# A change to a kernel

A Trainium2 kernel in raw Bass. Each change is traced through the code before it is run; then its result is given, and at the end why.

## The kernel

This version passes the check below. Parts that the changes do not touch are left out, as marked.

~~~python
from contextlib import ExitStack
import numpy as np
import concourse.bass as bass
from concourse import mybir
F32 = mybir.dt.float32
F32R = mybir.dt.float32r
BF16 = mybir.dt.bfloat16
U32 = mybir.dt.uint32
ALU = mybir.AluOpType
ACT = mybir.ActivationFunctionType
AX = mybir.AxisListType.X
RMAX = bass.bass_isa.ReduceOp.max
P = 128
B, T, C = 2, 512, 512
NT = B * T // P
TB = T // P
KC = C // P
H0, HD0, AK = 32, 16, 10
GH = P // HD0
# ... lines 20 to 27 left out
UNITS = E1 + SI // MI
TRI = TB * (TB + 1) // 2
class Stage:
    used = []
    def __init__(self, nc, ctx, name):
        self.nc, self.ctx, self.name = nc, ctx, name
    @classmethod
    def recycle(cls, nc):
        nc.clear_and_free_semaphores(cls.used)
        cls.used = []
        nc.all_engine_barrier()
    def sb(self, name, shape, dt=F32):
        return self.ctx.enter_context(self.nc.sbuf_tensor(f"{self.name}_{name}", shape, dt))
    def ps(self, name, shape, dt=F32):
        return self.ctx.enter_context(self.nc.psum_tensor(f"{self.name}_{name}", shape, dt))
# ... lines 43 to 48 stand in the diff
def peeled(eng, n, body):
    body(0)
    with eng.Fori(1, n - 1) as i:
        body(i)
    body(n - 1)
def three_passes(pe, out, w_hi, w_lo, m_hi, m_lo, first, last):
    pe.matmul(out, w_hi, m_hi, start=first, stop=False)
    pe.matmul(out, w_hi, m_lo, start=False, stop=False)
    return pe.matmul(out, w_lo, m_hi, start=False, stop=last)
def spread(ap, shape):
    return ap.unsqueeze(len(shape) - 1).broadcast_to(shape)
def load_stage(nc, env, dram):
    with ExitStack() as ctx:
        s = Stage(nc, ctx, "load")
        loaded = s.sem("loaded")
        with nc.Block() as block:
            @block.sync
            def _(sp):
                sp.dma_start(env["ident"][:, :], dram["ident"]).then_inc(loaded, 16)
                sp.dma_start(env["x"][:, :, :], dram["x"].rearrange("(t p) c -> p t c", p=P)).then_inc(loaded, 16)
                sp.wait_ge(loaded, 32)
def layernorm_stage(nc, env, name):
    x, xhi, xlo, ident = env["x"], env["xhi"], env["xlo"], env["ident"]
    with ExitStack() as ctx:
# ... lines 73 to 77 left out
        turned = [s.ps(f"turned{n}", [P, 512]) for n in range(8)]
# ... lines 79 to 81 left out
        banks = [(h, k) for h in range(B) for k in range(KC)]
        with nc.Block() as block:
            @block.vector
            def _(dve):
# ... lines 86 to 103 left out
                for t in range(NT):
                    dve.tensor_scalar(xn[:, t, :], x[:, t, :], mv[:, t, 0:1], rc[:, t:t + 1],
                                      ALU.subtract, ALU.mult).then_inc(xn_ready, 1)
                for n, (h, k) in enumerate(banks):
                    dve.wait_ge(hi_ready, n + 1)
                    dve.tensor_tensor(xlo[:, k, h * T:(h + 1) * T], turned[n][:, :], xhi[:, k, h * T:(h + 1) * T],
                                      ALU.subtract).then_inc(lo_ready, 1)
            @block.scalar
            def _(act):
                act.wait_ge(var_ready, 1)
                act.activation(sd[:, :], ve[:, :], ACT.Sqrt).then_inc(std_ready, 1)
                for n, (h, k) in enumerate(banks):
                    act.wait_ge(turned_ready, n + 1)
                    act.activation(xhi[:, k, h * T:(h + 1) * T], turned[n][:, :], ACT.Copy).then_inc(hi_ready, 1)
            @block.tensor
            def _(pe):
                for n, (h, k) in enumerate(banks):
                    pe.wait_ge(xn_ready, TB * (h + 1))
                    for t in range(TB):
                        last = pe.transpose(turned[n][:, t * P:(t + 1) * P], xn[:, h * TB + t, k * P:(k + 1) * P],
                                            ident[:, :])
                    last.then_inc(turned_ready, 1)
def lime_ffn_stage(nc, env, dram, name):
    x, xhi, xlo, ident = env["x"], env["xhi"], env["xlo"], env["ident"]
    with ExitStack() as ctx:
# ... lines 129 to 142 left out
        bank = [s.ps(f"bank{n}", [P, 512]) for n in range(8)]
# ... lines 144 to 147 left out
        logit_ready, exp_ready, gap_ready, sig_ready = (s.sem(n) for n in ("logit_ready", "exp_ready", "gap_ready", "sig_ready"))
# ... lines 149 to 152 left out
        with nc.Block() as block:
# ... lines 154 to 162 left out
            def _(pe):
# ... lines 164 to 192 left out
                for t in range(NT):
                    last = pe.transpose(bank[t // 4][0:RANK, t % 4 * P:(t % 4 + 1) * P], zp[:, t, :], ident[:, :])
# ... lines 195 to 202 left out
            def _(act):
                act.wait_ge(w_loaded, 16)
                act.wait_ge(al_copied, 1)
                act.activation(whi[:, :, :], w[:, :, :], ACT.Copy).then_inc(whi_ready, 1)
                act.wait_ge(logit_ready, 1)
                act.activation(ex[:, :, :], lg[:, :, :], ACT.Exp).then_inc(exp_ready, 1)
# ... lines 209 to 215 left out
            def _(dve):
# ... lines 217 to 225 left out
                dve.tensor_tensor(wlo[:, :, :], w[:, :, :], whi[:, :, :], ALU.subtract).then_inc(wlo_ready, 1)
# ... lines 227 to 247 left out
                dve.tensor_reduce(peak[:, :], signed[:, :, :], AX, ALU.max).then_inc(peak_ready, 1)
# ... lines 249 to 257 left out
                routed(dve.tensor_reduce(r1[:, :], lg[:, :, :], AX, ALU.max))
                dve.tensor_tensor(lg[:, :, :], lg[:, :, :], spread(r1[:, :], [P, NT, E0]), ALU.subtract).then_inc(logit_ready, 1)
                dve.wait_ge(exp_ready, 1)
                routed(dve.tensor_reduce(r2[:, :], ex[:, :, :], AX, ALU.add))
# ... lines 262 to 267 left out
                dve.tensor_tensor(lh[:, :, :], pr[:, :, :], spread(top[:, :, 1], [P, NT, E0]), ALU.subtract).then_inc(gap_ready, 1)
# ... lines 269 to 272 left out
                routed(dve.tensor_reduce(r1[:, :], mk[:, :, :], AX, ALU.add))
# ... lines 274 to 289 left out
def moe_stage(nc, env, dram, name):
    x, xhi, xlo, ident = env["x"], env["xhi"], env["xlo"], env["ident"]
    NC = KC * 2 * MI + C
    with ExitStack() as ctx:
# ... lines 294 to 303 left out
        gate = [s.ps(f"gate{n}", [P, T]) for n in range(2)]
        up = [s.ps(f"up{n}", [P, T]) for n in range(2)]
        down = [s.ps(f"down{n}", [P, C]) for n in range(TB)]
# ... lines 307 to 319 left out
        with nc.Block() as block:
# ... lines 321 to 361 left out
            def _(act):
                def split_hi(slot, n, downs):
                    wait(act, loaded[slot], 16 * n + 16)
                    wait(act, down_ready, downs)
                    act.activation(whi[slot][:, :], raw[slot][:, :], ACT.Copy).then_inc(whi_ready[slot], 1)
                def body(i):
                    last = isinstance(i, int) and i == last_pair
                    for j, (slot, half) in enumerate(STEPS):
# ... lines 370 to 374 left out
                        act.activation(ahi[half][:, :], prod[half][:, :], ACT.Copy).then_inc(ahi_ready, 1)
# ... lines 376 to 382 left out
            def _(pool):
                def split_lo(slot, n):
                    wait(pool, whi_ready[slot], n + 1)
                    pool.tensor_tensor(wlo[slot][:, :], raw[slot][:, :], whi[slot][:, :], ALU.subtract).then_inc(wlo_ready[slot], 1)
# ... lines 387 to 390 left out
            def _(dve):
                def body(i):
# ... lines 393 to 401 left out
                    for j, (slot, half) in enumerate(STEPS):
# ... lines 403 to 407 left out
                        dve.tensor_tensor(alo[half][:, :], prod[half][:, :], ahi[half][:, :], ALU.subtract).then_inc(alo_ready, 1)
# ... lines 409 to 412 left out
def router_stage(nc, env, dram, name, comb):
    xhi, xlo, ident = env["xhi"], env["xlo"], env["ident"]
    with ExitStack() as ctx:
# ... lines 416 to 423 left out
        top, at, atf = s.sb("top", [P, NT, 8]), s.sb("at", [P, NT, 8], U32), s.sb("atf", [P, NT, 8])
        wtop = s.sb("wtop", [P, NT, 2])
        lt = [s.ps(f"lt{n}", [P, 512]) for n in range(2)]
        lp = s.ps("lp", [P, NT, E1])
        loaded, zeroed, ghi_ready, glo_ready = (s.sem(n) for n in ("loaded", "zeroed", "ghi_ready", "glo_ready"))
        lt_ready, lt_copied, lp_ready = s.sem("lt_ready"), s.sem("lt_copied"), s.sem("lp_ready")
        route, logit_ready, exp_ready = s.sem("route"), s.sem("logit_ready"), s.sem("exp_ready")
        with nc.Block() as block:
# ... lines 432 to 437 left out
            def _(pe):
# ... lines 439 to 447 left out
                for t in range(NT):
                    last = pe.transpose(lp[:, t, :], lgt[:, t * P:(t + 1) * P], ident[0:E1, 0:E1])
                last.then_inc(lp_ready, 1)
            @block.scalar
            def _(act):
                act.wait_ge(loaded, 32)
                act.activation(ghi[:, :, :], gw[:, :, :], ACT.Copy).then_inc(ghi_ready, 1)
                act.wait_ge(logit_ready, 1)
                act.activation(ex[:, :, :], lg[:, :, :], ACT.Exp).then_inc(exp_ready, 1)
            @block.vector
            def _(dve):
# ... lines 459 to 466 left out
                dve.tensor_tensor(glo[:, :, :], gw[:, :, :], ghi[:, :, :], ALU.subtract).then_inc(glo_ready, 1)
# ... lines 468 to 471 left out
                routed(dve.tensor_reduce(mx[:, :], lp[:, :, :], AX, ALU.max))
                dve.tensor_tensor(lg[:, :, :], lp[:, :, :], spread(mx[:, :], [P, NT, E1]), ALU.subtract).then_inc(logit_ready, 1)
                dve.wait_ge(exp_ready, 1)
                routed(dve.tensor_reduce(sm[:, :], ex[:, :, :], AX, ALU.add))
# ... lines 476 to 481 left out
                for t in range(NT):
                    dve.max_index(at[:, t, :], top[:, t, :], pr[:, t, :]).then_inc(route, 1)
                step[0] += NT
                dve.wait_ge(route, step[0])
                routed(dve.tensor_copy(atf[:, :, :], at[:, :, :]))
# ... lines 487 to 495 left out
def gqa_stage(nc, env, dram, name):
    x, xhi, xlo, ident = env["x"], env["xhi"], env["xlo"], env["ident"]
    SCALE = float(D1) ** -0.5
    NU = B * G1
    with ExitStack() as ctx:
# ... lines 501 to 510 left out
        prob = [s.sb(f"prob{n}", [P, TB, T]) for n in range(2)]
        nmax, rsum, rinv = s.sb("nmax", [P, 2 * TB]), s.sb("rsum", [P, 2 * TB]), s.sb("rinv", [P, 2 * TB])
        pthi, ptlo = s.sb("pthi", [P, TB, T], F32R), s.sb("ptlo", [P, TB, T], F32R)
        ohi, olo = s.sb("ohi", [P, NU, T], F32R), s.sb("olo", [P, NU, T], F32R)
        work = [s.ps(f"work{n}", [P, 512]) for n in range(2)]
        score = [s.ps(f"score{n}", [P, T]) for n in range(2)]
        turned = [s.ps(f"turned{n}", [P, 512]) for n in range(2)]
        outp = [s.ps(f"outp{n}", [P, T]) for n in range(2)]
# ... lines 519 to 524 left out
        score_ready, nmax_ready, exp_ready = s.sem("score_ready"), s.sem("nmax_ready"), s.sem("exp_ready")
# ... lines 526 to 534 left out
        with nc.Block() as block:
# ... lines 536 to 544 left out
            def _(pe):
                def body(g):
# ... lines 547 to 563 left out
                    def scores(u, t):
# ... lines 565 to 567 left out
                        wait(pe, exp_ready, QT * g + max(n - 1, 0))
                        three_passes(pe, score[t % 2][:, :], col(qhi[u % 2], t), col(qlo[u % 2], t),
                                     khi[:, b * T:(b + 1) * T], klo[:, b * T:(b + 1) * T], True, True).then_inc(score_ready, 1)
                    def turn(u, t):
                        n = 4 * u + t
                        wait(pe, norm_ready, QT * g + n + 1)
                        wait(pe, ptlo_ready, QT * g + max(n - 1, 0))
                        for k in range(TB):
                            last = pe.transpose(col(turned[t % 2], k), prob[u % 2][:, t, k * P:(k + 1) * P], ident[:, :])
                        last.then_inc(turned_ready, 1)
# ... lines 578 to 603 left out
                    for half in range(2):
                        claim(half, VT_USE)
                        for t in range(TB):
                            last = pe.transpose(col(work[half], t), col(vt, half * TB + t), ident[:, :])
# ... lines 608 to 611 left out
                    for u in range(NU):
                        for t in range(TB):
# ... lines 614 to 616 left out
                            if u >= 1:
                                turn(u - 1, t)
# ... lines 619 to 621 left out
                    for t in range(TB):
                        turn(NU - 1, t)
# ... lines 624 to 627 left out
            def _(act):
                def split_hi(k, n):
                    wait(act, loaded[k], 16 * n + 16)
                    act.activation(whi[k][:, :], raw[k][:, :], ACT.Copy).then_inc(whi_ready[k], 1)
                def body(g):
                    last = isinstance(g, int) and g == LAST
                    def work_split(bank, use, out, scale=1.0):
                        wait(act, work_ready[bank], USES * g + use + 1)
                        act.activation(out, work[bank][:, :], ACT.Copy, scale=scale).then_inc(work_hi[bank], 1)
                    def q_split(u):
                        work_split(u % 2, Q_USE + u // 2, qhi[u % 2][:, :], SCALE)
                    def out_split(u):
                        wait(act, out_ready, NU * g + u + 1)
                        act.activation(ohi[:, u, :], outp[u % 2][:, :], ACT.Copy).then_inc(ohi_ready, 1)
                    def turned_split(u, t):
                        wait(act, turned_ready, QT * g + 4 * u + t + 1)
                        act.activation(pthi[:, :, t * P:(t + 1) * P], turned[t % 2][:, :].rearrange("p (k q) -> p k q", k=TB),
                                       ACT.Copy).then_inc(pthi_ready, 1)
                    for half in range(2):
                        work_split(half, K_USE, col(khi, half, T))
                    for half in range(2):
                        wait(act, work_ready[half], USES * g + V_USE + 1)
                        act.activation(col(vt, half, T), work[half][:, :], ACT.Copy).then_inc(work_free[half], 1)
# ... lines 651 to 653 left out
                    for u in range(NU):
                        for t in range(TB):
                            n, slot = 4 * u + t, u % 2 * TB + t
                            wait(act, nmax_ready, QT * g + n + 1)
                            act.activation(prob[u % 2][:, t, :], score[t % 2][:, :], ACT.Exp, bias=nmax[:, slot:slot + 1],
                                           accum_out=rsum[:, slot:slot + 1]).then_inc(exp_ready, 1)
                            if u >= 1:
                                turned_split(u - 1, t)
# ... lines 662 to 671 left out
                    for t in range(TB):
                        turned_split(NU - 1, t)
# ... lines 674 to 678 left out
            def _(pool):
                def split_lo(k, n, piece=0, pieces=1):
                    wait(pool, whi_ready[k], n + 1)
                    w = parts[k] // pieces
                    pool.tensor_tensor(col(wlo[k], piece, w), col(raw[k], piece, w), col(whi[k], piece, w),
                                       ALU.subtract).then_inc(wlo_ready[k], 1)
                def body(g):
                    last = isinstance(g, int) and g == LAST
                    for u in range(NU):
                        for t in range(TB):
                            slot = u % 2 * TB + t
                            wait(pool, rinv_ready, QT * g + 4 * u + t + 1)
                            pool.tensor_tensor(prob[u % 2][:, t, :], prob[u % 2][:, t, :],
# ... lines 692 to 702 left out
            def _(dve):
                def body(g):
                    def work_split(bank, his, hi, lo):
                        wait(dve, work_hi[bank], HIS * g + his + 1)
                        dve.tensor_tensor(lo, work[bank][:, :], hi, ALU.subtract).then_inc(work_free[bank], 1)
                    def q_split(u):
                        bank = u % 2
                        wait(dve, work_hi[bank], HIS * g + 2 + u // 2 + 1)
                        dve.scalar_tensor_tensor(out=qlo[bank][:, :], in0=work[bank][:, :], scalar=SCALE, in1=qhi[bank][:, :],
                                                 op0=ALU.mult, op1=ALU.subtract).then_inc(work_free[bank], 1)
                    def turned_split(u, t):
                        wait(dve, pthi_ready, QT * g + 4 * u + t + 1)
                        dve.tensor_tensor(ptlo[:, :, t * P:(t + 1) * P], turned[t % 2][:, :].rearrange("p (k q) -> p k q", k=TB),
                                          pthi[:, :, t * P:(t + 1) * P], ALU.subtract).then_inc(ptlo_ready, 1)
                    def out_split(u):
                        wait(dve, ohi_ready, NU * g + u + 1)
                        dve.tensor_tensor(olo[:, u, :], outp[u % 2][:, :], ohi[:, u, :], ALU.subtract).then_inc(olo_ready, 1)
# ... lines 720 to 729 left out
                    def row_max(u, t):
                        slot = u % 2 * TB + t
                        wait(dve, score_ready, QT * g + 4 * u + t + 1)
                        dve.tensor_reduce(nmax[:, slot:slot + 1], score[t % 2][:, :], AX, ALU.max, negate=True).then_inc(nmax_ready, 1)
                    for u in range(NU):
                        row_max(u, 0)
                        for t in range(TB):
# ... lines 737 to 739 left out
                            if u >= 1:
                                turned_split(u - 1, t)
                            wait(dve, exp_ready, QT * g + n + 1)
# ... lines 743 to 748 left out
                    for t in range(TB):
                        turned_split(NU - 1, t)
# ... lines 751 to 761 left out
def qkv_block(nc, env, dram, name, q, k, v, ak, av):
    xhi, xlo = env["xhi"], env["xlo"]
    with ExitStack() as ctx:
# ... lines 765 to 772 left out
        rot = [s.ps(f"rot{n}", [P, C]) for n in range(4)]
        plain = [s.ps(f"plain{n}", [P, C]) for n in range(2)]
        loaded, pre_loaded = [s.sem(f"loaded{n}") for n in range(3)], s.sem("pre_loaded")
        whi_ready, wlo_ready, pre_hi_ready, pre_lo_ready = (s.sem(n) for n in ("whi_ready", "wlo_ready", "pre_hi_ready", "pre_lo_ready"))
        rot_ready, turned, summed = s.sem("rot_ready"), s.sem("turned"), s.sem("summed")
# ... lines 778 to 782 left out
        with nc.Block() as block:
# ... lines 784 to 792 left out
            def _(pe):
                rots = plains = 0
                for c in range(3):
# ... lines 796 to 799 left out
                    for t in range(NT + (c > 0)):
# ... lines 801 to 805 left out
                        if c < 2 and not adapter:
                            out, ready = rot[rots % 4][:, :], rot_ready
                            if rots >= 4:
                                pe.wait_ge(turned, 3 * (rots - 3))
# ... lines 810 to 821 left out
            def _(act):
                def split(c, wait):
                    act.wait_ge(loaded[c], 16)
                    wait()
                    act.activation(whi[c % 2][:, :, :], raw[c % 2][:, :, :], ACT.Copy).then_inc(whi_ready, 1)
# ... lines 827 to 829 left out
                act.activation(pre_hi[:, :, :], pre[:, :, :], ACT.Copy).then_inc(pre_hi_ready, 1)
                split(2, lambda: act.wait_ge(rot_ready, NT))
                act.wait_ge(plain_ready, 1)
                act.activation(ak[:, :, :], plain[0][0:GH * AK, :].rearrange("p (g f) -> p g f", f=P), ACT.Copy).then_inc(plain_taken, 1)
                for t in range(NT):
                    act.wait_ge(plain_ready, t + 2)
                    act.activation(place(v, t), plain[(t + 1) % 2][:, :].rearrange("p (g f) -> p g f", f=P), ACT.Copy).then_inc(plain_taken, 1)
                act.wait_ge(plain_ready, NT + 2)
                act.activation(av[:, :, :], plain[(NT + 1) % 2][0:GH * AK, :].rearrange("p (g f) -> p g f", f=P), ACT.Copy)
            @block.gpsimd
            def _(pool):
                for n in range(2 * NT):
                    dst, t = (q, k)[n // NT], n % NT
                    pool.wait_ge(turned, 3 * (n + 1))
# ... lines 844 to 846 left out
            def _(dve):
                def split(c):
                    dve.wait_ge(whi_ready, c + 1)
                    dve.tensor_tensor(wlo[c % 2][:, :, :], raw[c % 2][:, :, :], whi[c % 2][:, :, :], ALU.subtract).then_inc(wlo_ready, 1)
# ... lines 851 to 853 left out
                dve.tensor_tensor(pre_lo[:, :, :], pre[:, :, :], pre_hi[:, :, :], ALU.subtract).then_inc(pre_lo_ready, 1)
                for n in range(2 * NT):
# ... lines 856 to 864 left out
                    dve.tensor_tensor(tc[n % 2][:, :, :], bank, cos, ALU.mult).then_inc(turned, 1)
                    dve.tensor_tensor(ts[n % 2][:, :, 0:half], bank[:, :, half:HD0], sin[:, :, 0:half], ALU.mult).then_inc(turned, 1)
                    dve.tensor_tensor(ts[n % 2][:, :, half:HD0], bank[:, :, 0:half], sin[:, :, half:HD0], ALU.mult).then_inc(turned, 1)
def heads_block(nc, env, dram, name, q, k, v, ak, av):
    xhi, xlo, ident = env["xhi"], env["xlo"], env["ident"]
# ... lines 870 to 876 left out
    with ExitStack() as ctx:
        s = Stage(nc, ctx, name)
        qe, ke = (s.sb(n, [P, TB * GH, 4, HD0], F32R) for n in ("qe", "ke"))
        ake = s.sb("ake", [GH * AK, GH, 4, HD0], F32R)
        qt, kt = (s.sb(n, [P, PAIRS, T], F32R) for n in ("qt", "kt"))
        akt = s.sb("akt", [P, PAIRS, 2 * AK], F32R)
        vzh, vzl = (s.sb(n, [P, (TB - 1) * GH * P + GH * SLOT], F32R) for n in ("vzh", "vzl"))
        avh, avl = s.sb("avh", [GH * AK, P], F32R), s.sb("avl", [GH * AK, P], F32R)
        prob = [s.sb(f"prob{n}", [P, TRI * P]) for n in range(2)]
        pth = [s.sb(f"pth{n}", [P, (TRI + 1) * P], F32R) for n in range(2)]
        ptl = [s.sb(f"ptl{n}", [P, (TRI + 1) * P], F32R) for n in range(2)]
        nmax, rsum, rinv = (s.sb(n, [P, 2 * TB]) for n in ("nmax", "rsum", "rinv"))
        NAG = TB * GH
        amax, asum, ainv, ginv = (s.sb(n, [P, NAG]) for n in ("amax", "asum", "ainv", "ginv"))
        asub, aprob = (s.sb(n, [P, NAG, AK]) for n in ("asub", "aprob"))
# ... lines 892 to 902 stand in the diff
        vz_hi, vz_lo, av_step = s.sem("vz_hi"), s.sem("vz_lo"), s.sem("av_step")
        turned_ready = s.sem("turned_ready")
        pair_copied = [s.sem("q_copied"), s.sem("k_copied")]
        small_ready, akt_ready = s.sem("small_ready"), s.sem("akt_ready")
        score_ready, nmax_ready, exp_ready, rinv_ready, norm_ready = (s.sem(n) for n in ("score_ready", "nmax_ready", "exp_ready", "rinv_ready", "norm_ready"))
        rinv3_ready, norm3_ready = s.sem("rinv3_ready"), s.sem("norm3_ready")
        pth_ready, ptl_ready, pv_done = s.sem("pth_ready"), s.sem("ptl_ready"), s.sem("pv_done")
        astep, asub_ready, aexp_ready, aprob_ready, aph_ready, apl_ready = (s.sem(n) for n in ("astep", "asub_ready", "aexp_ready", "aprob_ready", "aph_ready", "apl_ready"))
        out_ready, ohi_ready, olo_ready = s.sem("out_ready"), s.sem("ohi_ready"), s.sem("olo_ready")
        NCONST = 5
        QK = 2 * PAIRS
        TURNS = QK + 3 * GH
        ADAPTER_AT, ADAPTER_TURN_AT = 1, 4
        flat = lambda a: a[:, :, :, :].rearrange("p n s d -> p (n s d)")
# ... lines 917 to 920 left out
        def chunk(a, c):
            return a[:, chunk_at[c]:chunk_at[c] + P * len(chunks[c])]
        def chunk_of(bank, c):
            return bank[:, 0:P * len(chunks[c])]
        def diagonal(a, t):
            return a[:, t * GH * P:t * GH * P + GH * SLOT].rearrange("p (h w) -> p h w", w=SLOT)[:, :, 0:HD0]
        with nc.Block() as block:
            @block.sync
            def _(sp):
                for tile, src in ((maskf, "causal"), (pairmask[:, :], "pairmask"), (headmask[:, :], "headmask"), (gating[:, :], "gating")):
                    sp.dma_start(tile, dram[src]).then_inc(c_loaded, 16)
            @block.tensor
            def _(pe):
                def body(bg):
                    def turn_pair(n):
                        p, which = divmod(n, 2)
                        src = flat((qe, ke)[which])
                        if n >= 2:
                            wait(pe, pair_copied[which], PAIRS * bg + p)
                        else:
                            wait(pe, ptl_ready, 3 * GH * bg)
                        for t in range(TB):
                            at = (t * GH + 2 * p) * 4 * HD0
                            last = pe.transpose(turned[n % 2][:, t * P:(t + 1) * P], src[:, at:at + P].bitcast(F32), ident[:, :])
                        last.then_inc(turned_ready, 1)
                    def scores(j, t):
                        rows = slice((j % 2) * 64, (j % 2) * 64 + 64)
                        n = 4 * j + t
# ... lines 949 to 970 stand in the diff
                        wait(pe, ptl_ready, 3 * GH * bg + 3 * j + 3)
                        for n in range(TB):
                            w = max(TB - n, 2) * P
                            cols, vals = slice(turns[n], turns[n] + w), slice((n * GH + j) * P, (n * GH + j + 1) * P)
                            last = three_passes(pe, outp[:, T - w:T], vzh[:, vals], vzl[:, vals], pth[j % 2][:, cols], ptl[j % 2][:, cols],
                                                j == 0 and n == 0, False)
                        last.then_inc(pv_done, 1)
                    wait(pe, qe_lo, 2 * (bg + 1))
                    wait(pe, ke_lo, 2 * (bg + 1))
                    for n in range(QK):
                        turn_pair(n)
                    wait(pe, ake_lo, 2 * (bg + 1))
                    wait(pe, apl_ready, bg)
                    asrc = flat(ake)
                    for p in range(PAIRS):
                        last = pe.transpose(small[:, p * GH * AK:(p + 1) * GH * AK], asrc[:, p * P:(p + 1) * P].bitcast(F32), ident[0:GH * AK, 0:GH * AK])
                    last.then_inc(small_ready, 1)
# ... lines 988 to 995 stand in the diff
                                for p in range(PAIRS):
                                    at = t * GH * AK + p * 2 * AK
                                    last = pe.matmul(small[:, at:at + 2 * AK], qt[:, p, t * P:(t + 1) * P], akt[:, p, :], start=True, stop=True)
                            last.then_inc(small_ready, 1)
                        if j == ADAPTER_TURN_AT:
                            wait(pe, aprob_ready, bg + 1)
                            for t in range(TB):
                                last = pe.transpose(small[0:GH * AK, t * P:(t + 1) * P],
                                                    aprob[:, t * GH:(t + 1) * GH, :].rearrange("p h k -> p (h k)"), ident[:, :])
                            last.then_inc(small_ready, 1)
                        if j == 2:
                            wait(pe, vz_lo, TB * (bg + 1))
# ... lines 1008 to 1013 stand in the diff
                    values(GH - 1)
# ... lines 1015 to 1021 stand in the diff
                def body(bg):
                    def turned_split(j, c):
                        m = 3 * j + c
# ... lines 1025 to 1031 stand in the diff
                        for slot in at:
                            act.activation(slots(dst, slot), group(src, bg), ACT.Copy).then_inc(sem, 1)
                    for slot in (0, 1):
                        act.activation(slots(ake, slot), ak[:, bass.ds(bg // B, 1), :].rearrange("p a (h d) -> p (a h) d", d=HD0), ACT.Copy).then_inc(ake_hi, 1)
                    wait(act, out_ready, bg)
                    for t in range(TB):
                        act.activation(diagonal(vzh, t), v[:, bass.ds(bg, 1), t, :].rearrange("p a (h d) -> p (a h) d", d=HD0), ACT.Copy).then_inc(vz_hi, 1)
                    for p in range(PAIRS):
                        wait(act, turned_ready, TURNS * bg + 2 * p + 1)
                        act.activation(qt[:, p, :], turned[0][:, :], ACT.Copy).then_inc(pair_copied[0], 1)
                    for j in range(GH):
# ... lines 1043 to 1053 stand in the diff
                        if j == ADAPTER_TURN_AT + 1:
                            wait(act, small_ready, 3 * bg + 3)
                            act.activation(aph, small[0:GH * AK, :], ACT.Copy).then_inc(aph_ready, 1)
                    for c in range(3):
                        turned_split(GH - 1, c)
                    wait(act, out_ready, bg + 1)
                    act.activation(xh[:, bass.ds(bg * T, T)], outp[:, :], ACT.Copy).then_inc(ohi_ready, 1)
                wait(act, zeroed, 6)
                peeled(act, NG0 * B, body)
# ... lines 1063 to 1069 stand in the diff
                        wait(pool, rinv_ready, GH * bg + j + 1)
                        for t in range(TB - 1):
                            slot, w = j % 2 * TB + t, (t + 1) * P
                            part = prob[j % 2][:, starts[t]:starts[t] + w]
                            pool.tensor_tensor(part, part, rinv[:, slot:slot + 1].broadcast_to([P, w]), ALU.mult).then_inc(norm_ready, 1)
            @block.vector
            def _(dve):
                def body(bg):
# ... lines 1078 to 1084 stand in the diff
                        dve.reciprocal(rinv[:, slot + t0:slot + t1], rsum[:, slot + t0:slot + t1]).then_inc(
                            rinv3_ready if t1 == TB else rinv_ready, 1)
                    def adapter_softmax():
                        grp = small[:, 0:NAG * AK].rearrange("p (n k) -> p n k", k=AK)
                        wait(dve, small_ready, 3 * bg + 2)
                        dve.tensor_reduce(amax[:, :], grp, AX, ALU.max).then_inc(astep, 1)
                        wait(dve, astep, 4 * bg + 1)
                        dve.tensor_tensor(asub[:, :, :], grp, spread(amax[:, :], [P, NAG, AK]), ALU.subtract).then_inc(asub_ready, 1)
                    def adapter_norm():
                        wait(dve, aexp_ready, bg + 1)
                        dve.tensor_reduce(asum[:, :], aexp[:, :, :], AX, ALU.add).then_inc(astep, 1)
                        wait(dve, astep, 4 * bg + 2)
                        dve.reciprocal(ainv[:, :], asum[:, :]).then_inc(astep, 1)
                        wait(dve, astep, 4 * bg + 3)
                        dve.tensor_scalar(ginv[:, :], ainv[:, :], gating[:, 0:1], None, ALU.mult).then_inc(astep, 1)
                        wait(dve, astep, 4 * bg + 4)
                        dve.tensor_tensor(aprob[:, :, :], aexp[:, :, :], spread(ginv[:, :], [P, NAG, AK]), ALU.mult).then_inc(aprob_ready, 1)
                    for dst, src, hi, lo, at in ((qe, q, qe_hi, qe_lo, (1, 3)), (ke, k, ke_hi, ke_lo, (2, 3))):
                        wait(dve, hi, 2 * bg + 2)
                        for slot in at:
                            dve.tensor_tensor(slots(dst, slot), group(src, bg), slots(dst, 0), ALU.subtract).then_inc(lo, 1)
                    wait(dve, ake_hi, 2 * bg + 2)
                    for slot in (2, 3):
                        dve.tensor_tensor(slots(ake, slot), ak[:, bass.ds(bg // B, 1), :].rearrange("p a (h d) -> p (a h) d", d=HD0),
                                          slots(ake, 0), ALU.subtract).then_inc(ake_lo, 1)
                    for p in range(PAIRS):
                        wait(dve, turned_ready, TURNS * bg + 2 * p + 2)
                        dve.tensor_copy(kt[:, p, :], turned[1][:, :]).then_inc(pair_copied[1], 1)
                    wait(dve, small_ready, 3 * bg + 1)
                    dve.tensor_tensor(akt[:, :, :], small[:, 0:PAIRS * GH * AK].rearrange("p (a n) -> p a n", a=PAIRS)[:, :, 0:2 * AK],
                                      pairmask[:, :].unsqueeze(1).broadcast_to([P, PAIRS, 2 * AK]), ALU.mult).then_inc(akt_ready, 1)
                    for t in range(TB):
                        wait(dve, vz_hi, TB * bg + t + 1)
                        dve.tensor_tensor(diagonal(vzl, t), v[:, bass.ds(bg, 1), t, :].rearrange("p a (h d) -> p (a h) d", d=HD0),
                                          diagonal(vzh, t), ALU.subtract).then_inc(vz_lo, 1)
                    wait(dve, out_ready, bg)
                    dve.tensor_tensor(avb, av[:, bass.ds(bg // B, 1), :].rearrange("p a f -> p (a f)"), headmask[:, :], ALU.mult).then_inc(av_step, 1)
                    wait(dve, av_step, 3 * bg + 1)
                    dve.tensor_copy(avh[:, :], avb).then_inc(av_step, 1)
                    wait(dve, av_step, 3 * bg + 2)
# ... lines 1125 to 1143 stand in the diff
                            adapter_norm()
                        if j == ADAPTER_TURN_AT + 1:
                            wait(dve, aph_ready, bg + 1)
                            dve.tensor_tensor(apl[:, :], small[0:GH * AK, :], aph, ALU.subtract).then_inc(apl_ready, 1)
                    for c in range(3):
                        turned_split(GH - 1, c)
                    wait(dve, ohi_ready, bg + 1)
                    dve.tensor_tensor(xl[:, bass.ds(bg * T, T)], outp[:, :], xh[:, bass.ds(bg * T, T)], ALU.subtract).then_inc(olo_ready, 1)
                for a in (vzh, vzl):
                    dve.memset(a[:, :].bitcast(F32), 0.0).then_inc(zeroed, 1)
                for a in (*pth, *ptl):
                    dve.memset(a[:, ZERO:ZERO + P].bitcast(F32), 0.0).then_inc(zeroed, 1)
                wait(dve, zeroed, 6)
                wait(dve, c_loaded, 16 * 4)
                peeled(dve, NG0 * B, body)
def projection_block(nc, env, dram, name):
    x, xhi, xlo = env["x"], env["xhi"], env["xlo"]
    with ExitStack() as ctx:
        s = Stage(nc, ctx, name)
        raw, whi, wlo = s.sb("raw", [P, KC, C]), s.sb("whi", [P, KC, C], F32R), s.sb("wlo", [P, KC, C], F32R)
        bank = [s.ps(f"bank{n}", [P, C]) for n in range(4)]
        loaded, whi_ready, wlo_ready, out_ready, added = (s.sem(n) for n in ("loaded", "whi_ready", "wlo_ready", "out_ready", "added"))
        with nc.Block() as block:
# ... lines 1167 to 1170 left out
            def _(act):
                act.wait_ge(loaded, 16)
                act.activation(whi[:, :, :], raw[:, :, :], ACT.Copy).then_inc(whi_ready, 1)
# ... lines 1174 to 1185 left out
            def _(dve):
                dve.wait_ge(whi_ready, 1)
                dve.tensor_tensor(wlo[:, :, :], raw[:, :, :], whi[:, :, :], ALU.subtract).then_inc(wlo_ready, 1)
# ... lines 1189 to 1199 left out
                sp.wait_ge(stored, 16)
def macaron_kernel(nc, dram, out, stages=None):
    with ExitStack() as ctx:
        s = Stage(nc, ctx, "all")
        env = {"x": s.sb("x", [P, NT, C]), "ident": s.sb("ident", [P, P]),
               "xhi": s.sb("xhi", [P, KC, NT * P], F32R), "xlo": s.sb("xlo", [P, KC, NT * P], F32R)}
        Stage.used = []
        load_stage(nc, env, dram)
        for n, stage in enumerate((lime_ffn_stage, adapter_attention_stage, lime_ffn_stage, moe_stage, gqa_stage, moe_stage)):
            if stages is None or n in stages:
                layernorm_stage(nc, env, f"ln{n}")
                stage(nc, env, dram, f"st{n}")
            if n == 2:
                Stage.recycle(nc)
# ... lines 1214 to 1220 stand in the diff
    sign = np.where(np.arange(HD0) < HD0 // 2, -1.0, 1.0)
    cos, sin = np.cos(angle), np.sin(angle) * sign
    rope = np.stack([cos * 0.25, sin * 0.25, cos, sin]).astype(f).reshape(4, TB, P, HD0).transpose(2, 0, 1, 3)
    rows = np.arange(P)[:, None]
    return {
        "ident": np.eye(P, dtype=f),
        "pair": (rows == (np.arange(P)[None, :] | 1)).astype(f),
        "odd": np.stack([np.arange(P) % 2, -(np.arange(P) % 2)], 1).astype(f),
        "expert": np.broadcast_to(np.arange(E1, dtype=f), (P, E1)),
        "causal": causal,
        "rope": rope,
        "pairmask": (rows // 64 == np.arange(2 * AK)[None, :] // AK).astype(f),
        "headmask": (np.arange(GH * AK)[:, None] // AK == np.arange(P)[None, :] // HD0).astype(f),
    }
def layout(a):
# ... lines 1236 to 1239 left out
    units = [np.concatenate([chunked(gate_up[e]).reshape(P, -1), down[e].T], 1) for e in range(E1)]
    for n in range(SI // MI):
        gu = np.concatenate([sgu[n * MI:(n + 1) * MI], sgu[SI + n * MI:SI + (n + 1) * MI]], 0)
        units.append(np.concatenate([chunked(gu).reshape(P, -1), sdn[:, n * MI:(n + 1) * MI].T], 1))
    wq, wk, wv, wo = (a["L1_attn_" + n] for n in ("wq", "wk", "wv", "wo"))
    kv = [chunked(np.concatenate([wk[g * D1:(g + 1) * D1], wv[g * D1:(g + 1) * D1]], 0)).reshape(P, -1) for g in range(KV1)]
    qs = [np.concatenate([chunked(wq[h * D1:(h + 1) * D1]).reshape(P, -1) for h in range(g * G1, (g + 1) * G1)], 1) for g in range(KV1)]
    os = [np.concatenate([wo[:, h * D1:(h + 1) * D1].T for h in range(g * G1, (g + 1) * G1)], 1) for g in range(KV1)]
    prefix = np.concatenate([a["L0_attn_adapter_wte"]] * GH, 0)
    return {
        "x": a["L0_attn_x"].reshape(B * T, C),
        "w0": chunked(np.concatenate([a["L0_ffn_W"], a["L0_ffn_A"].T], 0)),
        "a_t": a["L0_ffn_A"].T, "l_t": a["L0_ffn_LiMEs"].T, "lime": a["L0_ffn_LiMEs"], "bmat": a["L0_ffn_Bmat"],
        "bias": np.broadcast_to(a["L0_ffn_b"], (P, C)),
        "w_attn": chunked(a["L0_attn_w_attn"]), "w_proj": chunked(a["L0_attn_w_proj"]),
        "prefix": chunked(prefix), "gating": np.broadcast_to(a["L0_attn_gating"], (P, 1)),
        "gate_w": chunked(a["L1_ffn_gate_w"]), "moe_w": np.stack(units),
        "gqa_kv": np.stack(kv), "gqa_q": np.stack(qs), "gqa_o": np.stack(os),
        **constants(),
    }
def kernel(**inputs):
# ... lines 1261 to 1263 left out
    arrays = {f"in_{n}": np.ascontiguousarray(v) for n, v in layout({k: np.asarray(v) for k, v in inputs.items()}).items()}
# ... lines 1265 to 1269 left out
~~~

## The check

Each version is built for the chip and then run in the instruction-level simulator with its race detector on. The run must end, and the outputs must be finite and agree with the reference within bounds. A version can fail by a data race, a semaphore race, a deadlock, NaN or inf, wrong values, a read of memory that it has not written, or a refusal by the build. The simulator fills memory that was never written with NaN and refuses most reads of bytes that still belong to an earlier tile.

## Change 1, to the kernel above

~~~diff
--- before.py
+++ after.py
@@ -43,6 +43,7 @@
     def sem(self, name):
         Stage.used.append(self.nc.alloc_semaphore(f"{self.name}_{name}"))
         return Stage.used[-1]
+MASKED = -3e38
 def wait(eng, sem, count):
     if not (isinstance(count, int) and count <= 0):
         eng.wait_ge(sem, count)
@@ -892,11 +893,12 @@
         aexp = asub
         avb = asub[0:GH * AK, :, :].rearrange("p n k -> p (n k)")[:, 0:P]
         aph, apl = ake[:, :, :, :].rearrange("p h s d -> p (h s d)"), s.sb("apl", [GH * AK, T], F32R)
-        identb, causal = s.sb("identb", [P, P], BF16), s.sb("causal", [P, P], BF16)
+        identb, causal = s.sb("identb", [P, P], BF16), s.sb("causal", [P, 2 * P], BF16)
         pairmask, headmask, gating = s.sb("pairmask", [P, 2 * AK]), s.sb("headmask", [GH * AK, P]), s.sb("gating", [P, 1])
         maskf = prob[0][:, 0:P]
-        score = [s.ps(f"score{n}", [P, 512]) for n in range(TB)]
-        turned = [s.ps(f"turned{n}", [P, 512]) for n in range(2)]
+        banks = [s.ps(f"score{n}", [P, 512]) for n in range(TB - 1)]
+        score = [banks[0][:, 0:2 * P], banks[0][:, 2 * P:4 * P], banks[1][:, 0:3 * P], banks[2][:, 0:4 * P]]
+        turned = [s.ps(f"turned{n}", [P, 512]) for n in range(3)]
         small, outp = s.ps("small", [P, 512]), s.ps("outp", [P, 512])
         c_loaded, c_ready, zeroed = s.sem("c_loaded"), s.sem("c_ready"), s.sem("zeroed")
         qe_hi, qe_lo, ke_hi, ke_lo, ake_hi, ake_lo = (s.sem(n) for n in ("qe_hi", "qe_lo", "ke_hi", "ke_lo", "ake_hi", "ake_lo"))
@@ -949,22 +951,23 @@
                         if t == 0 and j % 2 == 0:
                             for c in pair_copied:
                                 wait(pe, c, PAIRS * bg + j // 2 + 1)
-                        wait(pe, exp_ready, 4 * GH * bg + max(n - 3, 0))
+                        wait(pe, exp_ready, 4 * GH * bg + max(4 * (j - 1) + max(t, 1) + 1, 0))
                         w = max(t + 1, 2) * P
                         pe.matmul(score[t][:, 0:w], qt[rows, j // 2, t * P:(t + 1) * P], kt[rows, j // 2, 0:w],
                                   start=True, stop=False)
-                        pe.matmul(score[t][:, t * P:(t + 1) * P], identb[:, :], causal[:, :], start=False, stop=True).then_inc(score_ready, 1)
+                        m = 2 * P if t == 0 else P
+                        pe.matmul(score[t][:, t * P:t * P + m], identb[:, :], causal[:, 0:m], start=False, stop=True).then_inc(score_ready, 1)
                     def turn(j, c):
                         m = 3 * j + c
                         wait(pe, norm_ready, (TB - 1) * (GH * bg + j + 1))
                         wait(pe, norm3_ready, GH * bg + j + 1)
-                        if m < 2:
+                        if m >= 3:
+                            wait(pe, ptl_ready, 3 * GH * bg + m - 2)
+                        elif m < 2:
                             wait(pe, pair_copied[m], PAIRS * (bg + 1))
-                        else:
-                            wait(pe, ptl_ready, 3 * GH * bg + m - 1)
                         for n, (kn, t) in enumerate(chunks[c]):
                             at = starts[t] + kn * P
-                            last = pe.transpose(turned[m % 2][:, n * P:(n + 1) * P], prob[j % 2][:, at:at + P], ident[:, :])
+                            last = pe.transpose(turned[c][:, n * P:(n + 1) * P], prob[j % 2][:, at:at + P], ident[:, :])
                         last.then_inc(turned_ready, 1)
                     def values(j):
                         wait(pe, pth_ready, 3 * GH * bg + 3 * j + 3)
@@ -988,8 +991,6 @@
                     for j in range(GH):
                         for t in range(TB):
                             scores(j, t)
-                            if j >= 1 and t >= 1:
-                                turn(j - 1, t - 1)
                         if j == ADAPTER_AT:
                             wait(pe, akt_ready, bg + 1)
                             for t in range(TB):
@@ -1008,6 +1009,9 @@
                             wait(pe, olo_ready, bg)
                         if j >= 2:
                             values(j - 2)
+                        if j >= 1:
+                            for c in range(3):
+                                turn(j - 1, c)
                     for c in range(3):
                         turn(GH - 1, c)
                     values(GH - 2)
@@ -1015,7 +1019,7 @@
                     wait(pe, apl_ready, bg + 1)
                     wait(pe, av_step, 3 * (bg + 1))
                     three_passes(pe, outp[:, :], avh[:, :], avl[:, :], aph, apl[:, :], False, True).then_inc(out_ready, 1)
-                wait(pe, c_ready, 2)
+                wait(pe, c_ready, 3)
                 peeled(pe, NG0 * B, body)
             @block.scalar
             def _(act):
@@ -1025,7 +1029,7 @@
                         wait(act, turned_ready, TURNS * bg + QK + m + 1)
                         if j >= 2 and c == 0:
                             wait(act, pv_done, GH * bg + j - 1)
-                        act.activation(chunk(pth[j % 2], c), chunk_of(turned[m % 2], c), ACT.Copy).then_inc(pth_ready, 1)
+                        act.activation(chunk(pth[j % 2], c), chunk_of(turned[c], c), ACT.Copy).then_inc(pth_ready, 1)
                     wait(act, turned_ready, TURNS * bg)
                     wait(act, small_ready, 3 * bg)
                     for n, (dst, src, sem, at) in enumerate(((qe, q, qe_hi, (0, 2)), (ke, k, ke_hi, (0, 1)))):
@@ -1043,11 +1047,12 @@
                         for t in range(TB):
                             slot, n = j % 2 * TB + t, 4 * j + t
                             w = (t + 1) * P
-                            wait(act, nmax_ready, 4 * GH * bg + n + 1)
+                            wait(act, nmax_ready, 3 * GH * bg + 3 * j + max(t, 1))
                             act.activation(prob[j % 2][:, starts[t]:starts[t] + w], score[t][:, 0:w], ACT.Exp, bias=nmax[:, slot:slot + 1],
                                            accum_out=rsum[:, slot:slot + 1]).then_inc(exp_ready, 1)
-                            if j >= 1 and t >= 1:
-                                turned_split(j - 1, t - 1)
+                        if j >= 1:
+                            for c in range(3):
+                                turned_split(j - 1, c)
                         if j == ADAPTER_AT + 1:
                             wait(act, asub_ready, bg + 1)
                             act.activation(aexp[:, :, :], asub[:, :, :], ACT.Exp, scale=float(HD0 ** 0.5 / C ** 0.5)).then_inc(aexp_ready, 1)
@@ -1063,7 +1068,8 @@
             @block.gpsimd
             def _(pool):
                 wait(pool, c_loaded, 16 * 4)
-                pool.tensor_copy(causal[:, :], maskf).then_inc(c_ready, 1)
+                pool.tensor_copy(causal[:, 0:P], maskf).then_inc(c_ready, 1)
+                pool.memset(causal[:, P:2 * P], MASKED).then_inc(c_ready, 1)
                 pool.tensor_copy(identb[:, :], ident[:, :]).then_inc(c_ready, 1)
                 with pool.Fori(0, NG0 * B) as bg:
                     for j in range(GH):
@@ -1078,7 +1084,7 @@
                     def turned_split(j, c):
                         m = 3 * j + c
                         wait(dve, pth_ready, 3 * GH * bg + m + 1)
-                        dve.tensor_tensor(chunk(ptl[j % 2], c), chunk_of(turned[m % 2], c), chunk(pth[j % 2], c), ALU.subtract).then_inc(ptl_ready, 1)
+                        dve.tensor_tensor(chunk(ptl[j % 2], c), chunk_of(turned[c], c), chunk(pth[j % 2], c), ALU.subtract).then_inc(ptl_ready, 1)
                     def invert(j, t0, t1):
                         slot = j % 2 * TB
                         wait(dve, exp_ready, 4 * GH * bg + 4 * j + t1)
@@ -1125,19 +1131,19 @@
                     dve.tensor_tensor(avl[:, :], avb, avh[:, :], ALU.subtract).then_inc(av_step, 1)
                     for j in range(GH):
                         slot = j % 2 * TB
-                        for t in range(TB):
+                        wait(dve, score_ready, 4 * GH * bg + 4 * j + 2)
+                        dve.tensor_reduce(nmax[:, slot:slot + 2], banks[0][:, :].rearrange("p (t k) -> p t k", t=2), AX, ALU.max, negate=True).then_inc(nmax_ready, 1)
+                        for t in range(2, TB):
                             wait(dve, score_ready, 4 * GH * bg + 4 * j + t + 1)
                             dve.tensor_reduce(nmax[:, slot + t:slot + t + 1], score[t][:, 0:(t + 1) * P], AX, ALU.max, negate=True).then_inc(nmax_ready, 1)
-                            if j >= 1 and t >= 1:
-                                if t == TB - 1:
-                                    invert(j, 0, TB - 1)
-                                turned_split(j - 1, t - 1)
-                        if j == 0:
-                            invert(j, 0, TB - 1)
+                        invert(j, 0, TB - 1)
                         invert(j, TB - 1, TB)
                         wait(dve, rinv3_ready, GH * bg + j + 1)
                         part = prob[j % 2][:, starts[TB - 1]:TRI * P]
                         dve.tensor_scalar(part, part, rinv[:, slot + TB - 1:slot + TB], None, ALU.mult).then_inc(norm3_ready, 1)
+                        if j >= 1:
+                            for c in range(3):
+                                turned_split(j - 1, c)
                         if j == ADAPTER_AT + 1:
                             adapter_softmax()
                         if j == ADAPTER_AT + 2:
@@ -1214,7 +1220,7 @@
         store_stage(nc, env, out)
 def constants():
     f = np.float32
-    causal = np.where(np.arange(P)[None, :] <= np.arange(P)[:, None], f(0), f(-3e38)).astype(f)
+    causal = np.where(np.arange(P)[None, :] <= np.arange(P)[:, None], f(0), f(MASKED)).astype(f)
     theta = (f(1) / f(10000.0) ** (np.arange(0, HD0, 2, dtype=f) / f(HD0))).astype(f)
     angle = np.outer(np.arange(T, dtype=f), theta).astype(f)
     angle = np.concatenate([angle, angle], 1).astype(np.float64)
~~~

### Trace

**Step 1. The diff in order.**
- `MASKED = -3e38` becomes a module name, used by the pool memset and by `constants()`.
- `causal` grows from `[P, P]` to `[P, 2 * P]` BF16. Four score banks become `banks` of three: `score[0]` and `score[1]` are halves of `banks[0]`. `turned` grows from two banks to three.
- `scores`: new `exp_ready` wait, and the mask matmul is 256 wide for t = 0.
- `turn`: bank `turned[c]`, with new `ptl_ready` waits. PE calls `turn(j - 1, c)` after `values(j - 2)`.
- PE waits `c_ready` for 3. Pool adds a memset with a third increment.
- ACT: `nmax_ready` counts 3 per head, and the splits follow the four Exps.
- DVE: one reduction gives two maxima, both inverts come next, and the splits come last.

**Step 2. Space.** PSUM: 3 score + 3 turned + `small` + `outp` = 8 banks, where it was 4 + 2 + 2.

SBUF needs bytes per partition.
- Persistent: `x`, `xhi`, `xlo` 3 × 16384, `ident` 512, together 49664.
- q, k, v, judged from their indexing, 3 × 16384, and ak, av 2 × 2048, together 53248. Their allocation is left out.
- Heads: qe/ke 16384, ake 2048, qt/kt 16384, akt 320. vzh/vzl with SLOT = 144 (the value the diagonal layout implies) 33792. avh/avl 1024, prob 10240, pth/ptl 22528.
- Heads, small ones: nmax group 96, amax group 512, asub/aprob 2560, apl 2048, identb 256, causal 512, pairmask 80, headmask 512, gating 4. All heads tensors come to 109300.

The total is 212212. The Trainium skill's SBUF page gives 224 − 16 = about 208 KiB, which is 212992. About 780 bytes remain; rounding `gating` and `pairmask` up to 32 costs 44. It fits, though narrowly, and it rests on the unseen shapes.

**Step 3. Two groups in one bank: does `score[1]` damage `score[0]`?** For t = 0, `w = 256`: the matmul with `start=True` writes columns 0:256. The mask matmul with `causal[:, 0:m]`, m = 256, adds there with `stop=True`. Then t = 1 starts at columns 256:512.

The PSUM page says `first_mm` clears the bits of the whole bank but leaves the data. Group 0 has finished by then, so nothing later accumulates on it. Group 1's mask adds at columns 384:512, whose bits its own first matmul set. On the row tiles: t = 0 and t = 1 of one head use the same 64 rows, and the mask uses all 128, so the row groups overlap. The next head's other rows come only after the `exp_ready` wait. The data is kept.

**Step 4. Values of the mask.** Columns 0:128 of `causal` come from `maskf`, columns 128:256 from `pool.memset(causal[:, P:2 * P], MASKED)`. −3e38 is finite in bf16, and identity × mask gives one −3e38 plus zeros. Score plus that stays finite. The reduction over `[P, 2, 256]` sees t = 0's real keys in 0:128 and masked ones in 128:256, so the maximum is the diagonal block's. Exp reads only `0:w` = 0:128 for t = 0. For t = 1 the diagonal lies at 128:256 of its half, which is `t * P:t * P + m`. Correct.

Who writes `causal` before PE reads it? Pool makes three increments, and `wait(pe, c_ready, 3)` needs all of them. `maskf` lies in `prob[0]`; the first Exp over it follows a score, hence follows that wait.

**Step 5. `exp_ready` on PE.** Formula: `max(4 * (j - 1) + max(t, 1) + 1, 0)`.
- j = 0: −2, −2, −1, 0, all clamped to 0, so all Exps of the previous trip.
- j = 1: 2, 2, 3, 4.
- j = 7: 26, 26, 27, 28.

For t = 0 both Exps that read `banks[0]` are finished, and those followed DVE's reduction through `nmax_ready`. In the other direction DVE waits `score_ready` at 4j + 2, so both halves are written before it reads. PE then writes only `banks[1]` and `banks[2]`. No collision in `banks[0]`.

**Step 6. `nmax_ready`.** DVE increments once for slots 0 and 1, then for t = 2 and t = 3: 3 per head. ACT waits 3j + 1, 1, 2, 3 for t = 0..3. At j = 7, t = 3, that is 24 = 3 × GH, matching the next trip's base. The output `nmax[:, slot:slot + 2]` has the reduction's [P, 2] shape. Reuse at j + 2: DVE's `invert` waited for head j's four Exps.

**Step 7. Three `turned` banks.** Bank c is last used by m − 3, so `ptl_ready` at m − 2 is exactly its release. m = 0 and 1 wait for `pair_copied[m]`, all pairs. And m = 2, which has no wait? In trip 0 nobody used `turned[2]`. Later, `turn_pair(0)` has already made PE wait for `3 * GH * bg`, which covers the old trip's last split. DVE's split follows ACT's through `pth_ready`. The gap closes.

**Step 8. Can the reordering deadlock?**
- Head 0: PE scores; ACT Exps; DVE maxima, inverts, `norm3`; Pool norms.
- Head 1: PE scores(1) need head 0's Exps, then the adapter matmuls, then turn(0), which needs `norm_ready` 3 and `norm3_ready` 1, both from head 0. ACT does Exps(1), then split(0); DVE does its inverts(1), then split(0).
- Head 2: values(0) needs `pth_ready` and `ptl_ready` 3, made in head 1; turn(1) follows. ACT waits `asub_ready` after split(1); DVE produces it after split(1).
- Head 4: PE waits `aprob_ready`, which DVE makes at j = 3 from ACT's `aexp` at j = 2.
- Head 7: turn(6), then the tail turn(7), whose norms precede DVE's split(6). ACT's split(7, 0) waits `pv_done` 6, the end of values(5), which PE issues in head 7.

Every wait looks back to earlier work.

**Step 9. Reuse of `prob`, `rsum`, `rinv`, `pth`, `ptl`.** Exp of head j overwrites what turn(j − 2) read. ACT's split(j − 2), in iteration j − 1, waited on `turned_ready` for all three turns. `rinv` of head j follows score j, which PE issued after waiting for Pool's norms of j − 2. `pth` keeps its `pv_done` wait, and `ptl` follows `pth_ready`. In a new trip, `out_ready` covers the old values.

**Step 10. Forecast.** No fault was found. The riskiest new access is PE rewriting `banks[0]` while half of it may still be read; `max(t, 1) + 1` closes it by waiting for both Exps. The remaining doubt is the narrow SBUF margin, with some allocations left out. A pass is expected.

Verdict before the run: it passes the check (chance of passing: 87 in 100).

### Result

The version passed the check.

## Why change 1 passed

A near version failed with a data race:

~~~text
PsumBankConflict: PSUM bank conflict (core 0): DVE READ(st1b_score0) and the earlier PE WRITE(st1b_score0) both use PSUM bank 0, partitions 0-31, and nothing orders them: the earlier instruction is PE instruction #644 and engine DVE is only synchronized with PE instructions through #642.
Prior Instruction I-1360 :  PE Matmult out=[dt.float32@st1b_score0_set+384:[[512, 128], [1, 128]]] in=[dt.bfloat16@st1b_causal_set:[[128, 128], [1, 128]], dt.bfloat16@st1b_identb_set:[[128, 128], [1, 128]]] start_tensor_calc=False stop_tensor_calc=True tile_size=(128, 128) tile_position=(0, 0)  update:S[st1b_score_ready]++1
[cut]
~~~

From that version to this one (the hunks that bear on the fault; 4 others are left out):

~~~diff
--- before.py
+++ after.py
@@ -955,5 +956,6 @@
                         pe.matmul(score[t][:, 0:w], qt[rows, j // 2, t * P:(t + 1) * P], kt[rows, j // 2, 0:w],
                                   start=True, stop=False)
-                        pe.matmul(score[t][:, t * P:(t + 1) * P], identb[:, :], causal[:, :], start=False, stop=True).then_inc(score_ready, 1)
+                        m = 2 * P if t == 0 else P
+                        pe.matmul(score[t][:, t * P:t * P + m], identb[:, :], causal[:, 0:m], start=False, stop=True).then_inc(score_ready, 1)
                     def turn(j, c):
                         m = 3 * j + c
@@ -1046,5 +1048,5 @@
                             slot, n = j % 2 * TB + t, 4 * j + t
                             w = (t + 1) * P
-                            wait(act, nmax_ready, 4 * GH * bg + n + 1)
+                            wait(act, nmax_ready, 3 * GH * bg + 3 * j + max(t, 1))
                             act.activation(prob[j % 2][:, starts[t]:starts[t] + w], score[t][:, 0:w], ACT.Exp, bias=nmax[:, slot:slot + 1],
                                            accum_out=rsum[:, slot:slot + 1]).then_inc(exp_ready, 1)
@@ -1067,5 +1069,6 @@
             def _(pool):
                 wait(pool, c_loaded, 16 * 4)
-                pool.tensor_copy(causal[:, :], maskf).then_inc(c_ready, 1)
+                pool.tensor_copy(causal[:, 0:P], maskf).then_inc(c_ready, 1)
+                pool.memset(causal[:, P:2 * P], MASKED).then_inc(c_ready, 1)
                 pool.tensor_copy(identb[:, :], ident[:, :]).then_inc(c_ready, 1)
                 with pool.Fori(0, NG0 * B) as bg:
@@ -1129,5 +1132,7 @@
                     for j in range(GH):
                         slot = j % 2 * TB
-                        for t in range(TB):
+                        wait(dve, score_ready, 4 * GH * bg + 4 * j + 2)
+                        dve.tensor_reduce(nmax[:, slot:slot + 2], banks[0][:, :].rearrange("p (t k) -> p t k", t=2), AX, ALU.max, negate=True).then_inc(nmax_ready, 1)
+                        for t in range(2, TB):
                             wait(dve, score_ready, 4 * GH * bg + 4 * j + t + 1)
                             dve.tensor_reduce(nmax[:, slot + t:slot + t + 1], score[t][:, 0:(t + 1) * P], AX, ALU.max, negate=True).then_inc(nmax_ready, 1)
~~~

`score[0]` and `score[1]` now share one PSUM bank, so DVE must not read either half while PE is still writing the other. The passing version waits `wait(dve, score_ready, 4 * GH * bg + 4 * j + 2)`, which covers the mask matmuls of both t = 0 and t = 1, and then takes both maxima in one `tensor_reduce` over `banks[0]`. PE's next write into that bank waits for `exp_ready` to cover both Exps of the head, and those follow the reduction through `nmax_ready`.

The near version kept the loop `for t in range(TB)` with `4 * GH * bg + 4 * j + t + 1`. At t = 0 DVE went on after the first score, while PE wrote the second half. The message shows this: PE's write is `st1b_score0_set+384`, 128 wide, which is t = 1's mask block, and DVE is synchronized only through #642 while that write is #644. The bank rule is on the PSUM skill page, which guards by bank and quadrant rather than by address.

Reading both halves at once makes columns 128:256 part of t = 0's maximum. The 256-wide mask matmul, `pool.memset(causal[:, P:2 * P], MASKED)` and `wait(pe, c_ready, 3)` keep them masked.

The trace in hindsight. The forecast was right. Step 5 decided it: DVE waits at 4j + 2 and PE waits for both Exps. Step 4 closed the widened maximum.

False in step 5: "PE then writes only `banks[1]` and `banks[2]`". After scores(j, 1), PE also issues adapter matmuls into `small`, turns into `turned` and values into `outp`; these are other banks, so the conclusion stands.

Step 2 rested on left-out allocations and an assumed SLOT of 144; the run settles only that the build found space, not the sum. Step 8's order for heads 3 and 4 can be read from the printed lines and the diff; the run ended, so no deadlock was met. What the chip does was not run.

To carry over. To carry over: when two score tiles are packed into one PSUM bank, check that the reader's wait covers the last matmul into either half, or that the matmul it does not cover waits for the reader; that readers on different engines are ordered with each other; and that the next write to the bank waits for every reader of both halves.
